# A change to a kernel

A Trainium2 kernel in raw Bass. Each change is traced through the code before it is run; then its result is given, and at the end why.

## The inputs

The reference program's inputs, by name, type and shape:

~~~text
x: float32 [4, 512, 512]
ctx_1024: float32 [4, 512, 256]
mask_BxS2_bf1: bool [4, 512]
L0_attn_Wq_w: float32 [512, 512]
L0_attn_Wq_b: float32 [512]
L0_attn_Wk_w: float32 [32, 512]
L0_attn_Wk_b: float32 [32]
L0_attn_Wv_w: float32 [32, 512]
L0_attn_Wv_b: float32 [32]
L0_xattn_Wq: float32 [128, 256]
L0_xattn_bq: float32 [128]
L0_xattn_Wk: float32 [128, 256]
L0_xattn_bk: float32 [128]
L0_ffn_gate_up_packed: int32 [2816, 64]
L0_ffn_gate_up_scales: float16 [4, 2816]
L0_ffn_down_packed: int32 [512, 176]
L0_ffn_down_scales: float16 [11, 512]
L1_attn_Wqkv_w: float32 [1536, 512]
L1_attn_Wqkv_b: float32 [1536]
L1_attn_out_w: float32 [512, 512]
L1_attn_out_b: float32 [512]
L1_xattn_Wq: float32 [512, 2048]
L1_xattn_Wk: float32 [256, 1024]
L1_xattn_Wv: float32 [256, 1024]
L1_xattn_Wo: float32 [2048, 512]
L1_ffn_Wr: float32 [32, 512]
L1_ffn_U: float32 [32, 512, 16]
L1_ffn_V: float32 [32, 16, 512]
L1_ffn_attr: float32 [32, 32]
L1_ffn_Wa: float32 [1, 32]
~~~

## The kernel

This version passes the check below. Parts that the changes do not touch are left out, as marked.

~~~python
from contextlib import ExitStack
import concourse.bass as bass
from concourse import mybir
P = 128
F32 = mybir.dt.float32
F32R = mybir.dt.float32r
BF16 = mybir.dt.bfloat16
F16 = mybir.dt.float16
I32 = mybir.dt.int32
U32 = mybir.dt.uint32
U8 = mybir.dt.uint8
ALU = mybir.AluOpType
ACT = mybir.ActivationFunctionType
AX = mybir.AxisListType
B, S, D = 4, 512, 512
QT = S // P
T = B * QT
KC = D // P
TOK = B * S
NH, HD = 16, 32
C = 256
CC = C // P
class State:
# ... lines 24 to 29 left out
    def stage(self, build, *args):
        build(self, *args)
        self.nc.all_engine_barrier()
        self.nc.clear_and_free_semaphores(self.taken)
        self.nc.all_engine_barrier()
        self.taken = []
    def sems(self, *names):
        return [self.sem(n) for n in names]
def tensors(nc, stack):
    def sb(name, shape, dt):
        return stack.enter_context(nc.sbuf_tensor(name, shape, dt))
    def ps(name, shape, dt=F32):
        return stack.enter_context(nc.psum_tensor(name, shape, dt))
    return sb, ps
def reached(eng, sem, count):
    if not (isinstance(count, int) and count <= 0):
        eng.wait_ge(sem, count)
def setup(st, x_in):
    nc = st.nc
    x_loaded, zeroed, made = st.sems("x_loaded", "ident_zeroed", "ident_made")
    with nc.Block() as block:
        @block.sync
        def _(sp):
            sp.dma_start(st.x[:], x_in.rearrange("b (q p) d -> p (b q) d", p=P)).then_inc(x_loaded, 16)
            sp.wait_ge(x_loaded, 16)
        @block.gpsimd
        def _(pool):
            pool.memset(st.ident[:], 0.0).then_inc(zeroed, 1)
# ... lines 58 to 64 left out
class Preparation:
    def __init__(self, st, loads, jobs, fills):
        self.st, self.loads, self.jobs, self.fills, self.banks = st, loads, jobs, fills, []
        self.loaded, self.filled, self.turned, self.hi_done, self.lo_done = st.sems(
            "w_loaded", "w_filled", "w_turned", "w_hi", "w_lo")
    def load(self, sp):
        if self.fills:
            sp.wait_ge(self.filled, len(self.fills))
        for dst, src in self.loads:
            sp.dma_start(dst, src, allow_slow_non_contiguous=dst.shape[-1] <= 16).then_inc(self.loaded, 16)
# ... lines 75 to 77 left out
    def turn(self, pe, j):
        sources, hi, lo = self.jobs[j]
        bank = self.banks[j % len(self.banks)]
        if j == 0:
            pe.wait_ge(self.loaded, 16 * len(self.loads))
        if j >= len(self.banks):
            pe.wait_ge(self.lo_done, j - len(self.banks) + 1)
        at = 0
        for s in sources:
            rows, cols = s.shape
            last = pe.transpose(bank[0:cols, at:at + rows], s, self.st.ident[0:rows, 0:rows])
            at += rows
        last.then_inc(self.turned, 1)
# ... lines 91 to 99 left out
    def take_hi(self, act, j):
# ... lines 101 to 103 left out
        act.wait_ge(self.turned, j + 1)
        act.activation(hi, v, ACT.Copy).then_inc(self.hi_done, 1)
    def take_lo(self, dve, j):
# ... lines 107 to 110 left out
        dve.tensor_tensor(lo, v, hi.bitcast(F32), ALU.subtract).then_inc(self.lo_done, 1)
def norm_stats(st, dve, std_ready, var_ready, chain, bn, mv, weights):
    n = [0]
    def link(ins, k=1):
        n[0] += k
        ins.then_inc(chain, 1)
# ... lines 117 to 128 left out
    dve.scalar_tensor_tensor(mv[:, 1, :], mv[:, 5, :], 0.25, mv[:, 6, :], ALU.mult, ALU.add).then_inc(var_ready, 1)
# ... lines 130 to 132 left out
def norm_to_features(st, name, loads=(), jobs=(), fills=()):
    nc = st.nc
    R = 4
    var_ready, std_ready, chain, xn_ready, turned, hi_done, bank_free = st.sems(
        "var_ready", "std_ready", "norm_chain", "xn_ready", "x_turned", "xT_hi_done", "x_bank_free")
    prep = Preparation(st, loads, jobs, fills)
    with ExitStack() as stack:
        sb, ps = tensors(nc, stack)
# ... lines 141 to 143 left out
        bank = [ps(f"{name}_bank{s}", [P, KC, P]) for s in range(R)]
        prep.banks = [ps(f"{name}_w_bank{s}", [P, 512]) for s in range(R)] if jobs else []
        with nc.Block() as block:
            @block.sync
            def _(sp):
                prep.load(sp)
                if loads:
                    sp.wait_ge(prep.loaded, 16 * len(loads))
# ... lines 152 to 155 left out
            def _(dve):
# ... lines 157 to 160 left out
                def normalise(t):
                    if t >= R:
                        dve.wait_ge(bank_free, t - R + 1)
                    dve.tensor_scalar(xn[t % R][:], st.x[:, t, :], mv[:, 3, t:t + 1], mv[:, 4, t:t + 1], ALU.mult,
                                      ALU.add).then_inc(xn_ready, 1)
                for t in range(R - 1):
                    normalise(t)
                for t in range(T):
# ... lines 169 to 171 left out
                    cols = slice(t * P, (t + 1) * P)
                    dve.tensor_tensor(st.xT_lo[:, :, cols], bank[t % R][:], st.xT_hi[:, :, cols].bitcast(F32),
                                      ALU.subtract).then_inc(bank_free, 1)
            @block.scalar
            def _(act):
# ... lines 177 to 180 left out
                for t in range(T):
                    act.wait_ge(turned, t + 1)
                    act.activation(st.xT_hi[:, :, t * P:(t + 1) * P], bank[t % R][:], ACT.Copy).then_inc(hi_done, 1)
            @block.tensor
            def _(pe):
                for j in range(len(jobs)):
                    prep.turn(pe, j)
                for t in range(T):
# ... lines 189 to 191 left out
                    for c in range(KC):
                        last = pe.transpose(bank[t % R][:, c, :], xn[t % R][:, c * P:(c + 1) * P], st.ident[:])
                    last.then_inc(turned, 1)
def project(st, name, wT_hi, wT_lo, bias, kinds, q_dram, k_dram, v, vh):
# ... lines 196 to 201 left out
    rows = vh * HD
    V_LAG = min(NV, 2)
    projected, hi_done, lo_done, vT_ready, v_turned, v_read = st.sems(
        "projected", "hi_done", "lo_done", "vT_ready", "v_turned", "v_read")
    stored = st.sems("stored_0", "stored_1")
    with ExitStack() as stack:
        sb, ps = tensors(nc, stack)
# ... lines 209 to 211 left out
        bank = [ps(f"{name}_bank{s}", [P, S]) for s in range(2)]
        v_bank = ps(f"{name}_v_bank", [P, QT, P])
        with nc.Block() as block:
            @block.tensor
            def _(pe):
                pe.sem_inc(v_turned, 2)
                with pe.Fori(0, B) as b:
                    def turn_v(n):
                        pe.wait_ge(vT_ready, b * NV + n + 3)
                        pe.wait_ge(v_read, b * NV + n + 1)
                        for q in range(QT):
                            last = pe.transpose(v_bank[:, q, :], vT[n % 2][:, q * P:(q + 1) * P], st.ident[:])
                        last.then_inc(v_turned, 1)
                    for f in range(NT):
# ... lines 226 to 232 left out
                        for c in range(KC):
                            for w, m in ((wT_hi, st.xT_hi), (wT_hi, st.xT_lo), (wT_lo, st.xT_hi)):
                                last = pe.matmul(bank[f % 2][:], w[:, c, f * P:(f + 1) * P],
                                                 m[:, c, bass.ds(b * S, S)], start=(n == 0), stop=(n == 3 * KC - 1))
# ... lines 237 to 242 left out
            def _(act):
                act.sem_inc(vT_ready, 2)
                with act.Fori(0, B) as b:
# ... lines 246 to 253 left out
                            act.wait_ge(stored[f % 2], 32 * (b * in_slot[f % 2] + f // 2) + 32)
                            act.activation(hi[f % 2][:], bank[f % 2][:], ACT.Identity,
                                           bias=bias[:, f:f + 1]).then_inc(hi_done, 1)
            @block.vector
            def _(dve):
                dve.sem_inc(lo_done, NQK)
                dve.sem_inc(v_read, 1)
                with dve.Fori(0, B) as b:
                    for f in range(NT):
                        if f >= NQK:
                            n = f - NQK
                            dve.wait_ge(v_turned, b * NV + n + 3)
                            for q in range(QT):
                                last = dve.tensor_copy(v[:, b * QT + q, n * vh:(n + 1) * vh, 0:HD],
                                                       v_bank[:, q, 0:rows].rearrange("p (h d) -> p h d", h=vh))
                            last.then_inc(v_read, 1)
                        else:
                            dve.wait_ge(hi_done, b * NQK + f + 1)
                            dve.scalar_tensor_tensor(lo[f % 2][:], bank[f % 2][:], bias[:, f:f + 1],
                                                     hi[f % 2][:].bitcast(F32), ALU.add, ALU.subtract)\
                                .then_inc(lo_done, 1)
            @block.sync
            def _(sp):
                for s in range(2):
                    sp.sem_inc(stored[s], 32)
                with sp.Fori(0, B) as b:
                    for f in range(NQK):
                        dram, f0 = (q_dram, f) if kinds[f] == "q" else (k_dram, f - kinds.index("k"))
                        n = min(P, dram.shape[1])
                        sp.wait_ge(lo_done, b * NQK + f + 1 + NQK)
                        for part, tile in enumerate((hi, lo)):
                            sp.dma_start(dram[part, f0 * P:f0 * P + n, bass.ds(b * S, S)], tile[f % 2][0:n, :].bitcast(F32))\
                                .then_inc(stored[f % 2], 16)
                for s in range(2):
# ... lines 288 to 294 stand in the diff
    W = 2 * HD
# ... lines 296 to 421 stand in the diff
                    last = pool.memset(w[:], 0.0)
                last.then_inc(vs_cleared, 1)
                pool.wait_ge(vs_cleared, 1)
                for w in vs:
# ... lines 426 to 518 stand in the diff
    st.ident = sb("ident", [P, P], F32)
    st.ident_r = sb("ident_r", [P, P], F32R)
def features(st, stack, name):
    st.xT_hi = sb_tensor(st.nc, stack, f"{name}_xT_hi", [P, KC, TOK], F32R)
    st.xT_lo = sb_tensor(st.nc, stack, f"{name}_xT_lo", [P, KC, TOK], F32R)
def column(v):
    return v.rearrange("(p a) -> p a", a=1)
def layer0_attention(st, Wq_w, Wq_b, Wk_w, Wk_b, Wv_w, Wv_b):
    nc = st.nc
    kinds = ["q"] * KC + ["k", "v"]
    q_dram = nc.dram_tensor("l0_q", (2, D, TOK), F32).ap()
    k_dram = nc.dram_tensor("l0_k", (2, HD, TOK), F32).ap()
    with ExitStack() as outer:
        sb, _ = tensors(nc, outer)
        v = sb("l0_v", [P, T, 1, HD], F32)
        with ExitStack() as stack:
            sb, _ = tensors(nc, stack)
            features(st, stack, "l0")
            wT_hi = sb("l0_wT_hi", [P, KC, len(kinds) * P], F32R)
            wT_lo = sb("l0_wT_lo", [P, KC, len(kinds) * P], F32R)
            bias = sb("l0_bias", [P, len(kinds)], F32)
            with ExitStack() as loading:
                sb, _ = tensors(nc, loading)
                wq = sb("l0_wq", [P, KC, D], F32)
                wkv = sb("l0_wkv", [HD, 2, D], F32)
                loads = [(wq[:], Wq_w.rearrange("(f p) d -> p f d", p=P)),
                         (wkv[:, 0, :], Wk_w), (wkv[:, 1, :], Wv_w),
                         (bias[:, 0:KC], Wq_b.rearrange("(f p) -> p f", p=P)),
                         (bias[0:HD, KC:KC + 1], column(Wk_b)), (bias[0:HD, KC + 1:KC + 2], column(Wv_b))]
                jobs = [([wq[:, f, c * P:(c + 1) * P] for f in range(KC)],
                         wT_hi[:, c, 0:D], wT_lo[:, c, 0:D]) for c in range(KC)]
                jobs += [([wkv[:, n, c * P:(c + 1) * P]], wT_hi[:, c, D + n * P:D + n * P + HD],
                          wT_lo[:, c, D + n * P:D + n * P + HD]) for c in range(KC) for n in range(2)]
                fills = [w[:, :, D:].bitcast(F32) for w in (wT_hi, wT_lo)] + [bias[:, KC:]]
                norm_to_features(st, "l0a", loads, jobs, fills)
            project(st, "l0p", wT_hi, wT_lo, bias, kinds, q_dram, k_dram, v, 1)
        attend(st, "l0s", q_dram, k_dram, v, False, st.x)
def load_context(st, ctx_in, ctxT_hi, ctxT_lo, more_loads, more_jobs, name):
    with ExitStack() as stack:
        sb, _ = tensors(st.nc, stack)
# ... lines 559 to 564 left out
def feature_attention(st, ctx_in, Wq, bq, Wk, bk):
    nc = st.nc
    assert S == D
    with ExitStack() as stack:
        sb, ps = tensors(nc, stack)
# ... lines 570 to 590 left out
        work = [ps(f"fa_work{n}", [P, 512]) for n in range(2)]
        energy = ps("fa_energy", [P, QT, S])
        turn = [ps(f"fa_turn{n}", [P, 512]) for n in range(2)]
        worked, work_read, hi_done, scored, nmax_ready, exp_done, rden_done, prob_ready, turned, att_hi, turn_read = \
            st.sems("worked", "work_read", "hi_done", "scored", "nmax_ready", "exp_done", "rden_done", "prob_ready",
                    "turned", "att_hi", "turn_read")
# ... lines 597 to 600 left out
        with nc.Block() as block:
            @block.tensor
            def _(pe):
# ... lines 604 to 614 left out
                def energies(b):
                    pe.wait_ge(work_read, qk_use(b, 1) + 1)
                    for q in range(QT):
# ... lines 618 to 620 left out
                        last.then_inc(scored, 1)
                def turn_attention(b):
                    pe.wait_ge(prob_ready, b + 1)
                    for k in range(QT):
# ... lines 625 to 629 left out
                        last.then_inc(turned, 1)
# ... lines 631 to 651 left out
            def _(act):
# ... lines 653 to 656 left out
                def exponentials(b):
                    for q in range(QT):
                        act.wait_ge(nmax_ready, QT * b + q + 1)
                        act.activation(prob[:, q, :], energy[:, q, :], ACT.Exp, bias=nmax[:, q:q + 1],
                                       accum_out=den[:, q:q + 1]).then_inc(exp_done, 1)
                take_qk(0)
                exponentials(0)
                for b in range(B):
                    for k in range(QT):
                        act.wait_ge(turned, QT * b + k + 1)
                        act.activation(attT_hi[:, k, :], turn[k % 2][:], ACT.Copy).then_inc(att_hi, 1)
# ... lines 668 to 671 left out
            def _(dve):
                def take_qk(b):
                    for n in range(2):
                        dve.wait_ge(hi_done, 2 * b + n + 1)
                        dve.scalar_tensor_tensor(lo[n][:], work[n][:], bias[:, n:n + 1], hi[n][:].bitcast(F32),
                                                 ALU.add, ALU.subtract).then_inc(work_read, 1)
                def maxima(b):
                    if b:
                        dve.wait_ge(exp_done, QT * b)
                    for q in range(QT):
                        dve.wait_ge(scored, QT * b + q + 1)
                        dve.tensor_reduce(nmax[:, q:q + 1], energy[:, q, :], AX.X, ALU.max, negate=True)\
                            .then_inc(nmax_ready, 1)
                def normalise(b):
                    dve.wait_ge(exp_done, QT * b + QT)
                    if b:
                        dve.wait_ge(prob_ready, b)
                    dve.reciprocal(rden[:], den[:]).then_inc(rden_done, 1)
                    dve.wait_ge(rden_done, b + 1)
                    for q in range(QT):
                        last = dve.tensor_scalar(prob[:, q, :], prob[:, q, :], rden[:, q:q + 1], None, ALU.mult)
                    last.then_inc(prob_ready, 1)
# ... lines 694 to 700 left out
                for b in range(B):
                    for k in range(QT):
                        dve.wait_ge(att_hi, QT * b + k + 1)
                        dve.tensor_tensor(attT_lo[:, k, :], turn[k % 2][:], attT_hi[:, k, :].bitcast(F32),
                                          ALU.subtract).then_inc(turn_read, 1)
# ... lines 706 to 713 left out
def turn_scales(nc, st, scale, gate_up_scales, down_scales, weights):
    NC = scale.shape[2]
    with ExitStack() as stack:
        sb, ps = tensors(nc, stack)
# ... lines 718 to 723 left out
        s32_ready, s_turned = st.sems("s32_ready", "s_turned")
# ... lines 725 to 745 left out
def packed_ffn(st, gate_up_packed, gate_up_scales, down_packed, down_scales):
    nc = st.nc
    I = gate_up_packed.shape[0] // 2
    NC = I // P
    WORDS = D // 8
    MAG, SIGN, BASE = 7 << 22, 1 << 31, 124 << 23
    with ExitStack() as stack:
        sb, ps = tensors(nc, stack)
# ... lines 754 to 756 left out
        scale = sb("ffn_scale", [P, 2, NC, 3, KC], F32)
# ... lines 758 to 774 left out
        turn = [ps(f"ffn_turn{s}", [P, 512]) for s in range(2)]
# ... lines 776 to 778 left out
        mag_in, mag_ready, sgn_ready, csc_ready, f_ready, scaled, w_ready, turned, w_hi, turn_read = st.sems(
            "mag_in", "mag_ready", "sgn_ready", "csc_ready", "f_ready", "scaled", "w_ready", "turned",
            "w_hi", "turn_read")
        gu_done, silu_done, h_ready, h_hi_done, h_lo_done, y_done, y_read, y_zero, sq_done, ms_ready, rms_ready = \
            st.sems("gu_done", "silu_done", "h_ready", "h_hi_done", "h_lo_done", "y_done", "y_read", "y_zero",
# ... lines 784 to 790 left out
        with nc.Block() as block:
# ... lines 792 to 795 left out
            def _(pe):
                def turn_weights(c, n):
# ... lines 798 to 802 left out
                    last.then_inc(turned, 1)
# ... lines 804 to 858 left out
            def _(act):
                act.sem_inc(silu_done, 2)
                def scale_weights(c):
                    act.wait_ge(csc_ready, c + 1)
                    act.wait_ge(f_ready, c + 1)
                    for n in range(3):
                        for k in range(KC):
                            col = n * KC + k
                            last = act.activation(w32[:, n, k * P:(k + 1) * P], w32[:, n, k * P:(k + 1) * P],
                                                  ACT.Identity, bias=csc[:, 1, col:col + 1],
                                                  scale=csc[:, 0, col:col + 1])
                    last.then_inc(scaled, 1)
                def take_hi(c, s, n):
                    act.wait_ge(turned, 3 * c + n + 1)
                    dst = dn_hi[s][:] if n == 2 else gu_hi[s][:, n, :, :].rearrange("p k f -> p (k f)")
                    act.activation(dst, turn[n % 2][:], ACT.Copy).then_inc(w_hi, 1)
# ... lines 875 to 879 left out
                def take_h(c, b):
                    u = B * c + b
                    act.wait_ge(h_ready, u + 3)
                    act.activation(h_hi[b % 2][:], h32[b % 2][:], ACT.Copy).then_inc(h_hi_done, 1)
# ... lines 884 to 912 left out
            def _(dve):
# ... lines 914 to 916 left out
                def unpack(c, part):
                    dst, keep, at = ((mag, MAG, 22), (sgn, SIGN - (1 << 32), 28))[part]
# ... lines 919 to 936 left out
                def values(c):
# ... lines 938 to 1029 left out
        last = eng_pe.transpose(bank[:, c * P:(c + 1) * P], source[:, c * P:(c + 1) * P], ident)
    return last
def layer1_attention(st, Wqkv_w, Wqkv_b, out_w, out_b):
    nc = st.nc
    kinds = ["q"] * KC + ["k"] * KC + ["v"] * KC
    q_dram = nc.dram_tensor("l1_q", (2, D, TOK), F32).ap()
    k_dram = nc.dram_tensor("l1_k", (2, D, TOK), F32).ap()
    with ExitStack() as outer:
        sb, _ = tensors(nc, outer)
# ... lines 1039 to 1062 left out
def sb_tensor(nc, stack, name, shape, dt=F32):
    return stack.enter_context(nc.sbuf_tensor(name, shape, dt))
def output_projection(st, ao, w_hi, w_lo, bias):
    nc = st.nc
    with ExitStack() as stack:
        sb, ps = tensors(nc, stack)
# ... lines 1069 to 1071 left out
        turn = [ps(f"op_turn{s}", [P, D]) for s in range(2)]
        bank = [ps(f"op_bank{s}", [P, D]) for s in range(2)]
        copied, turned, hi_done, lo_done, done, read, biased = st.sems(
# ... lines 1075 to 1143 left out
def routed_mixture(st, Wr, U, V, attr, Wa, out):
    nc = st.nc
    NS, R = Wr.shape[0], U.shape[2]
# ... lines 1147 to 1149 left out
    with ExitStack() as stack:
        sb, ps = tensors(nc, stack)
# ... lines 1152 to 1177 left out
        top = sb("mix_top", [P, T, 8], F32)
# ... lines 1179 to 1205 left out
        with nc.Block() as block:
# ... lines 1207 to 1327 left out
            def _(dve):
# ... lines 1329 to 1378 left out
                for b in range(B):
                    dve.wait_ge(gT_hi_done, b + 1)
                    cols = slice(b * S, (b + 1) * S)
# ... lines 1382 to 1414 left out
def cross_attention(st, ctx_in, mask, Wq, Wk, Wv, Wo):
    nc = st.nc
    HX = 128
# ... lines 1418 to 1421 left out
    scale = HX ** -0.5
    with ExitStack() as stack:
        sb, ps = tensors(nc, stack)
# ... lines 1425 to 1453 left out
        t_bank = [ps(f"xa_t_bank{n}", [P, S]) for n in range(2)]
        o_bank = ps("xa_o_bank", [P, S])
# ... lines 1456 to 1462 left out
            out_done, added = st.sems("scored", "maxed", "exp_done", "clamped", "inverted", "turned", "pT_hi_done",
                                      "pT_lo_done", "weighed", "o_hi_done", "o_lo_done", "out_done", "added")
# ... lines 1465 to 1481 left out
        with nc.Block() as block:
            @block.sync
            def _(sp):
                def load(g):
                    for i, n in enumerate(STAGING):
                        before = g * PIECES + (-1, -2, 0, 1, 2)[i]
                        reached(sp, split, 2 * before + 2 if not (is_first(g) and i < 2) else 0)
                        if i == 0:
                            view = raw[n][:].rearrange("p (n c f) -> p n c f", n=2, c=CC)
                            for m, w in enumerate((Wk, Wv)):
                                sp.dma_start(view[:, m, :, :], w[:, bass.ds(g * HX, HX)]
                                             .rearrange("(c p) f -> p c f", p=P)).then_inc(raw_in[n], 16)
                        elif i < 3:
                            rows = slice((i - 1) * D // 2, i * D // 2)
                            sp.dma_start(raw[n][:].rearrange("p (c f) -> p c f", c=KC // 2),
                                         Wq[rows, bass.ds(g * NR * HX, NR * HX)].rearrange("(c p) f -> p c f", p=P))\
                                .then_inc(raw_in[n], 16)
                        else:
                            sp.dma_start(raw[n][:], Wo[bass.ds((g * NR + i - 3) * HX, HX), :]).then_inc(raw_in[n], 16)
# ... lines 1501 to 1507 left out
            def _(pool):
# ... lines 1509 to 1511 left out
                def split_weights(g):
                    loaded = ((64 * g + 32, 0), (32 * g + 16, 1), (64 * g + 48, 0), (32 * g + 32, 1), (64 * g + 64, 0))
# ... lines 1514 to 1534 left out
            def _(pe):
                def ctx_projection(u, bank, n):
                    cols = bass.ds(u % B * S, S)
# ... lines 1538 to 1553 left out
                def project_q(u, r, part):
                    cols = bass.ds(u % B * S, S)
# ... lines 1556 to 1571 left out
                def score(u, s, r, q):
                    n = NR * u + r
                    if q == 0:
                        pe.wait_ge(q_lo_done, n + 1)
                    reached(pe, maxed, QT * n + q - 1)
                    tile = slice(q * P, (q + 1) * P)
                    products(pe, s_bank[q % 2][:], [(q_hi[r][:, tile], k_hi[s][:]), (q_hi[r][:, tile], k_lo[s][:]),
                                                    (q_lo[r][:, tile], k_hi[s][:])]).then_inc(scored, 1)
# ... lines 1580 to 1587 left out
                def weigh(u, s, r, kt):
                    n = NR * u + r
                    pe.wait_ge(pT_lo_done, QT * n + kt + 1)
                    if kt == 0:
                        reached(pe, o_lo_done, n)
                        pe.wait_ge(v_lo_done, u + 1)
                    keys = slice(kt * HX, (kt + 1) * HX)
                    for m, (v, p_) in enumerate(((v_hi, pT_hi), (v_hi, pT_lo), (v_lo, pT_hi))):
                        last = pe.matmul(o_bank[:], v[s][:, keys], p_[:, kt % (QT - 1), :], start=(kt == 0 and m == 0),
                                         stop=(kt == QT - 1 and m == 2))
                    if kt == 0:
                        last.then_inc(weighed_first, 1)
                    if kt == QT - 1:
                        last.then_inc(weighed, 1)
# ... lines 1602 to 1749 left out
            def _(dve):
# ... lines 1751 to 1759 left out
                def maximum(u, r, q):
                    n = NR * u + r
                    dve.wait_ge(scored, QT * n + q + 1)
                    reached(dve, turned, QT * n)
                    dve.wait_ge(mask_ready, u + 1)
                    dve.sem_inc(maximum_next, 1)
                    dve.tensor_tensor_reduce(prob[:, q, :], s_bank[q % 2][:], mask_bias[:], -scale, -LOW * 1e-5,
                                             ALU.add, ALU.min, nmax[:, q:q + 1]).then_inc(maxed, 1)
# ... lines 1768 to 1845 left out
        st = State(nc, ctx)
# ... lines 1847 to 1854 left out
def kernel(**inputs):
# ... lines 1856 to 1861 left out
    for name in _INS:
        a = _np.ascontiguousarray(inputs[name])
        arrays[f"in_{name}_dram"] = a
        args.append(nc.dram_tensor(f"in_{name}_dram", a.shape, _mybir.dt.from_np(a.dtype), kind="ExternalInput").ap())
    for i, (shape, dtype) in enumerate(_OUTS):
        dt = _mybir.dt.from_np(_np.dtype(dtype))
        args.append(nc.dram_tensor(f"out_{i}_dram", shape, dt, kind="ExternalOutput").ap())
# ... lines 1869 to 1871 left out
~~~

## The check

Each version is built for the chip and then run in the instruction-level simulator with its race detector on. The run must end, and the outputs must be finite and agree with the reference within bounds. A version can fail by a data race, a semaphore race, a deadlock, NaN or inf, wrong values, a read of memory that it has not written, or a refusal by the build. The simulator fills memory that was never written with NaN and refuses most reads of bytes that still belong to an earlier tile.

## Change 1, to the kernel above

~~~diff
--- before.py
+++ after.py
@@ -288,7 +288,7 @@
                     sp.wait_ge(stored[s], 32 * (B * in_slot[s] + 1))
 def attend(st, name, q_dram, k_dram, v, per_head, out):
     nc = st.nc
-    N = B * NH
+    NP = B * NH // 2
     scale = HD ** -0.5
     STK = 3 * HD
     R = 4
@@ -296,126 +296,147 @@
     maxed, max_read, ms_ready, mrow_turned, mrow_ready, scored, exp_done, weighed, oT_ready, turned, o_read = st.sems(
         "maxed", "max_read", "ms_ready", "mrow_turned", "mrow_ready", "scored", "exp_done", "weighed", "oT_ready",
         "turned", "o_read")
-    max_hi_done, rden_done, on_done, ks_made, vs_cleared, vs_made, v_staged, oT_cleared = st.sems(
-        "max_hi_done", "rden_done", "on_done", "ks_made", "vs_cleared", "vs_made", "v_staged", "oT_cleared")
+    max_hi_done, rden_done, on_done, ks_made, vs_cleared, vs_made, v_staged, ms_cleared = st.sems(
+        "max_hi_done", "rden_done", "on_done", "ks_made", "vs_cleared", "vs_made", "v_staged", "ms_cleared")
     loaded = st.sems(*(f"qk_loaded_{s}" for s in range(R)))
     add = out is st.x
+    KN = 2 if per_head else 1
     with ExitStack() as stack:
         sb, ps = tensors(nc, stack)
-        qs, ks = ([sb(f"{name}_{side}{s}", [P, S], F32R) for s in range(R)] for side in "qk")
-        pT = [sb(f"{name}_pT{s}", [P, QT, S], F32) for s in range(R)]
-        mx = sb(f"{name}_mx", [P, QT, 1], F32)
-        ms = [sb(f"{name}_ms{s}", [P, QT, 2], F32R) for s in range(2)]
+        qs = [sb(f"{name}_q{s}", [P, 2, S], F32R) for s in range(R)]
+        ks = [sb(f"{name}_k{s}", [P, KN, S], F32R) for s in range(R)]
+        pT = [sb(f"{name}_pT{s}", [P, 2, QT, S], F32) for s in range(2)]
+        mx = sb(f"{name}_mx", [P, 2, QT], F32)
+        ms = [sb(f"{name}_ms{s}", [P, QT, 2, HD], F32R) for s in range(2)]
         rden = sb(f"{name}_rden", [P, QT, 2, 1], F32)
         warm = sb(f"{name}_warm", [P, 1], F32)
         on = sb(f"{name}_on", [P, QT, 2, HD], F32)
         vs = [sb(f"{name}_vs{s}", [P, QT, 2, W], F32) for s in range(2)]
         oT = sb(f"{name}_oT", [P, S], F32)
-        max_bank = ps(f"{name}_max_bank", [P, 2, S])
-        score_bank = ps(f"{name}_score_bank", [P, QT, S])
+        max_bank = [ps(f"{name}_max_bank{g}", [P, 2, S]) for g in range(2)]
+        score_bank = [ps(f"{name}_score_bank{g}", [P, S]) for g in range(2)]
         o_bank = ps(f"{name}_o_bank", [P, S])
-        m_bank = ps(f"{name}_m_bank", [P, QT, P])
-        o4 = o_bank[:].rearrange("p (q n d) -> p q n d", q=QT, n=2)
+        t_bank = ps(f"{name}_t_bank", [P, S])
+        o4 = t_bank[:].rearrange("p (q n d) -> p q n d", q=QT, n=2)
         def rounds(eng, body):
             for s in range(R):
                 body(s, s)
-            with eng.Fori(1, N // R - 1) as j:
+            with eng.Fori(1, NP // R - 1) as j:
                 for s in range(R):
                     body(R * j + s, s)
             for s in range(R):
-                body(N - R + s, s)
-        def early(i, n):
-            return isinstance(i, int) and i < n
-        def late(i, n):
-            return isinstance(i, int) and i >= N - n
+                body(NP - R + s, s)
+        def early(p, n):
+            return isinstance(p, int) and p < n
+        def late(p, n):
+            return isinstance(p, int) and p >= NP - n
         with nc.Block() as block:
             @block.sync
             def _(sp):
-                def load(i, s):
-                    b, h = i // NH, i % NH
-                    cols, rows = bass.ds(b * S, S), bass.ds(h * HD, HD)
-                    krows = rows if per_head else slice(0, HD)
-                    sp.dma_start(qs[s][0:HD, :].bitcast(F32), q_dram[0, rows, cols]).then_inc(loaded[s], 16)
-                    sp.dma_start(qs[s][HD:3 * HD, :].bitcast(F32), q_dram[:, rows, cols]).then_inc(loaded[s], 16)
-                    sp.dma_start(ks[s][0:2 * HD, :].bitcast(F32), k_dram[:, krows, cols]).then_inc(loaded[s], 16)
-                    sp.dma_start(ks[s][2 * HD:3 * HD, :].bitcast(F32), k_dram[0, krows, cols]).then_inc(loaded[s], 16)
+                def load(p, s):
+                    b, h = p // (NH // 2), p % (NH // 2)
+                    cols, rows = bass.ds(b * S, S), bass.ds(h * W, W)
+                    q_src = q_dram[:, rows, cols].rearrange("t (n d) s -> t d n s", n=2)
+                    k_src = k_dram[:, rows if per_head else slice(0, HD), cols].rearrange("t (n d) s -> t d n s", n=KN)
+                    for dst, part, src in ((qs[s], 0, q_src[0]), (ks[s], 2, k_src[0])):
+                        sp.dma_start(dst[part * HD:part * HD + HD].bitcast(F32), src).then_inc(loaded[s], 16)
+                    for n in range(2):
+                        sp.dma_start(qs[s][(n + 1) * HD:(n + 2) * HD].bitcast(F32), q_src[n]).then_inc(loaded[s], 16)
+                        sp.dma_start(ks[s][n * HD:(n + 1) * HD].bitcast(F32), k_src[n]).then_inc(loaded[s], 16)
                 for s in range(R):
                     load(s, s)
-                with sp.Fori(1, N // R) as j:
+                with sp.Fori(1, NP // R) as j:
                     for s in range(R):
-                        i = R * j + s
-                        sp.wait_ge(scored, 2 * (i - R + 1))
-                        load(i, s)
+                        p = R * j + s
+                        sp.wait_ge(scored, 8 * (p - R + 1))
+                        load(p, s)
             @block.tensor
             def _(pe):
-                def maxes(i, s, half):
-                    if half == 0:
-                        pe.wait_ge(loaded[s], 64 // R * (i - s) + 64)
-                    pe.wait_ge(max_read, 2 * i + half + 1)
-                    for q in range(2):
-                        c = (2 * half + q) * P
-                        last = pe.matmul(max_bank[:, q, :], qs[s][0:STK, c:c + P], ks[s][0:STK, :],
-                                         start=True, stop=True)
-                    last.then_inc(maxed, 1)
-                def max_rows(i, s):
-                    pe.wait_ge(ms_ready, i + 1)
-                    pe.wait_ge(mrow_ready, i + 1)
+                def maximum(p, s, j):
+                    n, q = j // QT, j % QT
+                    if j == 0:
+                        pe.wait_ge(loaded[s], 96 // R * (p - s) + 96)
+                    if q % 2 == 0:
+                        pe.wait_ge(max_read, 4 * p + j // 2 + 1)
+                    ins = pe.matmul(max_bank[q // 2][:, q % 2, :], qs[s][0:STK, n, q * P:(q + 1) * P],
+                                    ks[s][0:STK, n % KN, :], start=True, stop=True)
+                    if q % 2:
+                        ins.then_inc(maxed, 1)
+                def max_rows(p, s):
+                    pe.wait_ge(ms_ready, p + 1)
+                    reached(pe, o_read, p - 2)
                     for q in range(QT):
-                        last = pe.matmul(m_bank[0:2, q, :], ms[s % 2][:, q, :], st.ident_r[:], start=True, stop=True)
+                        last = pe.matmul(t_bank[0:HD + 2, q * P:(q + 1) * P],
+                                         ms[s % 2][:, q, :, :].rearrange("p n w -> p (n w)")[:, 0:HD + 2],
+                                         st.ident_r[:], start=True, stop=True)
                     last.then_inc(mrow_turned, 1)
-                def scores(i, s, half):
-                    pe.wait_ge(mrow_ready, i + 2)
-                    pe.wait_ge(exp_done, 2 * i + half + 1)
-                    for kt in (2 * half, 2 * half + 1):
-                        last = pe.matmul(score_bank[:, kt, :], ks[s][0:STK + 2, kt * P:(kt + 1) * P],
-                                         qs[s][0:STK + 2, :], start=True, stop=True)
-                    last.then_inc(scored, 1)
-                def weigh(i, s, kt):
+                def score(p, s, k):
+                    n, kt = k % 2, k // 2
+                    if k == 0:
+                        pe.wait_ge(mrow_ready, 2 * p + 2)
+                    pe.wait_ge(exp_done, 8 * p + k + 1)
+                    pe.matmul(score_bank[n][:], ks[s][0:STK + 2, n % KN, kt * P:(kt + 1) * P], qs[s][0:STK + 2, n, :],
+                              start=True, stop=True).then_inc(scored, 1)
+                def weigh(p, s, kt):
                     if kt == 0:
-                        pe.wait_ge(v_staged, i // 2 + 1)
-                        pe.wait_ge(o_read, i // 2 + 1)
-                        pe.wait_ge(exp_done, 2 * i + 6)
+                        pe.wait_ge(v_staged, p + 1)
+                        reached(pe, oT_ready, p)
+                    pe.wait_ge(exp_done, 8 * p + 2 * kt + 4)
                     for n in range(2):
-                        last = pe.matmul(o_bank[W * n:W * n + W, :], vs[s // 2][:, kt, n, :], pT[s + n][:, kt, :],
+                        last = pe.matmul(o_bank[W * n:W * n + W, :], vs[s % 2][:, kt, n, :], pT[s % 2][:, n, kt, :],
                                          start=(kt == 0), stop=(kt == QT - 1))
                     if kt == QT - 1:
                         last.then_inc(weighed, 1)
-                def turn(i):
-                    pe.wait_ge(oT_ready, i // 2 + 1)
+                def turn(p):
+                    pe.wait_ge(oT_ready, p + 1)
+                    pe.wait_ge(mrow_ready, 2 * NP if late(p, 2) else 2 * (p + 3))
+                    if late(p, 2):
+                        pe.wait_ge(o_read, p)
                     for q in range(QT):
-                        last = pe.transpose(o_bank[:, q * P:(q + 1) * P], oT[:, q * P:(q + 1) * P], st.ident[:])
+                        last = pe.transpose(t_bank[:, q * P:(q + 1) * P], oT[:, q * P:(q + 1) * P], st.ident[:])
                     last.then_inc(turned, 1)
-                def step(i, s):
-                    ahead = not late(i, 2)
-                    scores(i, s, 0)
-                    scores(i, s, 1)
-                    if ahead:
-                        maxes(i + 2, (s + 2) % R, 0)
-                    if s % 2 and not early(i, 2):
-                        turn(i - 3)
-                    if not late(i, 1):
-                        max_rows(i + 1, (s + 1) % R)
-                    if s % 2 == 0 and not early(i, 2):
-                        for kt in range(QT):
-                            weigh(i - 2, (s - 2) % R, kt)
-                    if ahead:
-                        maxes(i + 2, (s + 2) % R, 1)
-                pe.sem_inc(mrow_turned, 1)
-                for i in range(2):
-                    maxes(i, i, 0)
-                    maxes(i, i, 1)
+                def step(p, s):
+                    ahead, next_rows = not late(p, 2), not late(p, 1)
+                    def m(j):
+                        if ahead:
+                            maximum(p + 2, (s + 2) % R, j)
+                    score(p, s, 0)
+                    m(0)
+                    score(p, s, 1)
+                    m(1)
+                    score(p, s, 2)
+                    m(2)
+                    score(p, s, 3)
+                    m(3)
+                    score(p, s, 4)
+                    if next_rows:
+                        max_rows(p + 1, (s + 1) % R)
+                    m(4)
+                    score(p, s, 5)
+                    m(5)
+                    score(p, s, 6)
+                    score(p, s, 7)
+                    m(6)
+                    m(7)
+                    for kt in range(QT):
+                        weigh(p, s, kt)
+                    if not early(p, 1):
+                        turn(p - 1)
+                for p in range(2):
+                    for j in range(8):
+                        maximum(p, p, j)
                 pe.wait_ge(ks_made, 1)
                 max_rows(0, 0)
                 rounds(pe, step)
-                for kt in range(QT):
-                    weigh(N - 2, R - 2, kt)
-                turn(N - 2)
+                turn(NP - 1)
             @block.gpsimd
             def _(pool):
-                pool.memset(oT[:], 0.0).then_inc(oT_cleared, 1)
-                pool.wait_ge(oT_cleared, 1)
+                for w in ms:
+                    last = pool.memset(w[:].bitcast(F32), 0.0)
+                last.then_inc(ms_cleared, 1)
+                pool.wait_ge(ms_cleared, 1)
                 for s in range(R):
-                    last = pool.memset(ks[s][STK:STK + 2, :].bitcast(F32), 1.0)
+                    last = pool.memset(ks[s][STK:STK + 2].bitcast(F32), 1.0)
                 last.then_inc(ks_made, 1)
                 pool.wait_ge(ks_made, 1)
                 for w in vs:
@@ -426,93 +447,99 @@
                     last = pool.memset(w[:, :, :, HD:HD + 1], 1.0)
                 last.then_inc(vs_made, 1)
                 pool.wait_ge(vs_made, 1)
-                pool.sem_inc(weighed, 2)
-                with pool.Fori(0, N // 4) as j:
+                def stage(p, s):
+                    b, h = p // (NH // 2), p % (NH // 2) * 2
+                    reached(pool, weighed, p - 1)
+                    for n in range(2):
+                        values = v[:, bass.ds(b * QT, QT), bass.ds(h + n, 1) if per_head else slice(0, 1), :]
+                        last = pool.tensor_copy(vs[s][:, :, n:n + 1, 0:HD], values)
+                    last.then_inc(v_staged, 1)
+                for s in range(2):
+                    stage(s, s)
+                with pool.Fori(1, NP // 2) as j:
                     for s in range(2):
-                        p = 2 * j + s
-                        b, h = p // (NH // 2), p % (NH // 2) * 2
-                        pool.wait_ge(weighed, p + 1)
-                        for n in range(2):
-                            values = v[:, bass.ds(b * QT, QT), bass.ds(h + n, 1) if per_head else slice(0, 1), :]
-                            last = pool.tensor_copy(vs[s][:, :, n:n + 1, 0:HD], values)
-                        last.then_inc(v_staged, 1)
+                        stage(2 * j + s, s)
             @block.scalar
             def _(act):
                 act.sem_inc(exp_done, 2)
-                act.sem_inc(mrow_ready, 1)
-                def rows(i, s):
-                    act.wait_ge(mrow_turned, i + 2)
-                    act.activation(qs[s][STK:STK + 2, :], m_bank[0:2, :, :].rearrange("p q c -> p (q c)"),
-                                   ACT.Copy).then_inc(mrow_ready, 1)
-                def take_oT(i):
-                    act.wait_ge(weighed, i // 2 + 3)
-                    act.activation(oT[:], o_bank[:], ACT.Copy).then_inc(oT_ready, 1)
-                def step(i, s):
-                    if s % 2 and not early(i, 2):
-                        take_oT(i - 3)
-                    for half in range(2):
-                        tiles = slice(2 * half, 2 * half + 2)
-                        act.wait_ge(scored, 2 * i + half + 1)
-                        act.wait_ge(weighed, i // 2 + 1)
-                        act.activation(pT[s][:, tiles, :], score_bank[:, tiles, :], ACT.Exp, scale=scale)\
+                def rows(p, s):
+                    act.wait_ge(mrow_turned, p + 1)
+                    for n in range(2):
+                        act.activation(qs[s][STK:STK + 2, n, :], t_bank[HD * n:HD * n + 2, :], ACT.Copy)\
+                            .then_inc(mrow_ready, 1)
+                def step(p, s):
+                    for k in range(8):
+                        n, kt = k % 2, k // 2
+                        act.wait_ge(scored, 8 * p + k + 1)
+                        if k == 0:
+                            reached(act, weighed, p - 1)
+                        act.activation(pT[s % 2][:, n, kt, :], score_bank[n][:], ACT.Exp, scale=scale)\
                             .then_inc(exp_done, 1)
-                    if not late(i, 1):
-                        rows(i + 1, (s + 1) % R)
+                    if not late(p, 1):
+                        rows(p + 1, (s + 1) % R)
                 act.activation(warm[:], st.ident[:, 0:1], ACT.Exp)
-                act.wait_ge(oT_cleared, 1)
                 rows(0, 0)
                 rounds(act, step)
-                take_oT(N - 2)
             @block.vector
             def _(dve):
-                def reduce(i, half):
-                    if half == 0:
-                        reached(dve, ms_ready, i)
-                    dve.wait_ge(maxed, 2 * i + half + 1)
-                    dve.tensor_reduce(mx[:, 2 * half:2 * half + 2, 0], max_bank[:], AX.X, ALU.max)\
+                def reduce(p, h):
+                    if h == 0:
+                        reached(dve, ms_ready, p)
+                    dve.wait_ge(maxed, 4 * p + h + 1)
+                    half = h % 2
+                    dve.tensor_reduce(mx[:, h // 2, 2 * half:2 * half + 2], max_bank[half][:], AX.X, ALU.max)\
                         .then_inc(max_read, 1)
-                def split_max(i, s):
-                    dve.wait_ge(max_read, 2 * i + 3)
-                    reached(dve, mrow_turned, i)
-                    dve.tensor_scalar(ms[s % 2][:, :, 0:1], mx[:], -1.0, None, ALU.mult).then_inc(max_hi_done, 1)
-                    dve.wait_ge(max_hi_done, i + 1)
-                    dve.scalar_tensor_tensor(ms[s % 2][:, :, 1:2], mx[:], -1.0, ms[s % 2][:, :, 0:1].bitcast(F32),
-                                             ALU.mult, ALU.subtract).then_inc(ms_ready, 1)
-                def dest(i):
-                    return out[:, bass.ds(i // NH * QT, QT), bass.ds(i % NH * HD, 2 * HD)]\
+                def split_max(p, s):
+                    dve.wait_ge(max_read, 4 * p + 6)
+                    reached(dve, mrow_turned, p - 1)
+                    if early(p, 1):
+                        dve.wait_ge(ms_cleared, 1)
+                    m = ms[s % 2][:].rearrange("p q n w -> p n q w")
+                    top = mx[:].rearrange("p n (q a) -> p n q a", a=1)
+                    dve.tensor_scalar(m[:, :, :, 0:1], top, -1.0, None, ALU.mult).then_inc(max_hi_done, 1)
+                    dve.wait_ge(max_hi_done, p + 1)
+                    dve.scalar_tensor_tensor(m[:, :, :, 1:2], top, -1.0, m[:, :, :, 0:1].bitcast(F32), ALU.mult,
+                                             ALU.subtract).then_inc(ms_ready, 1)
+                def take_oT(p):
+                    dve.wait_ge(weighed, p + 1)
+                    reached(dve, turned, p)
+                    dve.tensor_copy(oT[:], o_bank[:]).then_inc(oT_ready, 1)
+                def dest(p):
+                    return out[:, bass.ds(p // (NH // 2) * QT, QT), bass.ds(p % (NH // 2) * W, W)]\
                         .rearrange("p q (n d) -> p q n d", n=2)
-                def normalise(i):
-                    pair = i // 2
-                    dve.wait_ge(turned, pair + 1)
+                def normalise(p):
+                    dve.wait_ge(turned, p + 1)
                     dve.reciprocal(rden[:], o4[:, :, :, HD:HD + 1]).then_inc(rden_done, 1)
-                    dve.wait_ge(rden_done, pair + 1)
+                    dve.wait_ge(rden_done, p + 1)
                     if add:
-                        reached(dve, on_done, pair)
-                    dve.tensor_tensor(on[:] if add else dest(i), o4[:, :, :, 0:HD],
+                        reached(dve, on_done, p)
+                    dve.tensor_tensor(on[:] if add else dest(p), o4[:, :, :, 0:HD],
                                       rden[:].to_broadcast([P, QT, 2, HD]), ALU.mult).then_inc(o_read, 1)
-                def add_out(i):
+                def add_out(p):
                     if add:
-                        dve.wait_ge(o_read, i // 2 + 2)
-                        dve.tensor_tensor(dest(i), dest(i), on[:], ALU.add).then_inc(on_done, 1)
-                def step(i, s):
-                    if not late(i, 2):
-                        reduce(i + 2, 0)
-                    if s % 2 and not early(i, 2):
-                        normalise(i - 3)
-                    if not late(i, 2):
-                        reduce(i + 2, 1)
-                        split_max(i + 2, s)
-                    if s % 2 and not early(i, 2):
-                        add_out(i - 3)
-                dve.sem_inc(max_read, 1)
-                dve.sem_inc(o_read, 1)
-                for i in range(2):
-                    reduce(i, 0)
-                    reduce(i, 1)
-                    split_max(i, i)
+                        dve.wait_ge(o_read, p + 1)
+                        dve.tensor_tensor(dest(p), dest(p), on[:], ALU.add).then_inc(on_done, 1)
+                def step(p, s):
+                    if not early(p, 1):
+                        take_oT(p - 1)
+                    if not early(p, 2):
+                        normalise(p - 2)
+                    if not late(p, 2):
+                        for h in range(4):
+                            reduce(p + 2, h)
+                        split_max(p + 2, s)
+                    if not early(p, 2):
+                        add_out(p - 2)
+                dve.sem_inc(max_read, 2)
+                for p in range(2):
+                    for h in range(4):
+                        reduce(p, h)
+                    split_max(p, p)
                 rounds(dve, step)
-                normalise(N - 2)
-                add_out(N - 2)
+                take_oT(NP - 1)
+                for p in range(NP - 2, NP):
+                    normalise(p)
+                    add_out(p)
 def persistent(st):
     sb, _ = tensors(st.nc, st.ctx)
     st.x = sb("x_res", [P, T, D], F32)
~~~

### Trace

1. Hunks in order.
- `NP = B*NH//2` = 32 replaces N = 64: the unit becomes a pair of heads.
- `ms_cleared` replaces `oT_cleared`; `KN` is added.
- `qs` becomes [P,2,S], `ks` [P,KN,S], `pT` two slots of [P,2,QT,S], and `mx` [P,2,QT]. `ms` becomes [P,QT,2,HD].
- PSUM becomes `max_bank` ×2, `score_bank` ×2, `o_bank` and `t_bank`.
- Loads are six DMAs per pair.
- The PE step is interleaved. `t_bank` serves both `max_rows` and `turn`.
- Pool clears `ms` and stages with `reached(weighed, p - 1)`.
- ACT makes eight exps and two row copies per pair.
- DVE takes over `take_oT`, with new reduce, split and normalise counts.

2. Space. PSUM holds `max_bank` 2 × 4 KiB, `score_bank` 2 × 2 KiB, and `o_bank` and `t_bank` 2 KiB each. That is 16 KiB, exactly the eight banks. In SBUF, `qs` is 16 KiB, `ks` 16 or 8 KiB, `pT` unchanged at 32 KiB and `ms` 2 KiB. Growth is about 18 KiB at most. Layer 1's other allocations are left out, so no total can be formed. With x, v and an output of 32 KiB each, the visible sum is near 170 KiB of roughly 208.

3. Loads. Does each part still get the right hi/lo? `q_src` is [2,32,2,512]. Part 0 gets hi, and the loop gives parts 1 and 2 hi and lo, as before. `ks` gets hi, lo, then hi in part 2, so the products stay hi·hi + hi·lo + lo·hi. Shapes are [32,2,512] on both sides, or [32,1,512] for shared k. Increments are 6 × 16 = 96; `96 // R * (p - s) + 96` gives 96 for p=0..3, 192 for p=4..7 and 768 at p=31. Reuse: `scored >= 8 * (p - R + 1)` gives 8 at p=4, meaning all scores of pair 0. PE's earlier maxima on that slot precede those scores in its in-order matmul stream.

4. Max banks. Use u = 4p+h goes to bank h%2, whose previous use is u-2. PE waits `max_read >= 4p + j//2 + 1` = u+1; with the base 2 this is u-1 reduces, which includes u-2. Pair 0, h=0,1 pass on the base, and h=2 waits for 3, one real reduce. DVE waits `maxed >= 4p+h+1`, incremented after the odd q, so both halves of the tensor are written. `split_max` waits 4p+6 = 2 + 4(p+1). `mx` is rewritten only after `reached(ms_ready, p)`. These counts hold.

5. `ms` contents. `max_rows` reads 34 columns: 0,1 for n=0, 32,33 for n=1, and 2..31, which nobody on DVE writes. Could those be NaN? Pool memsets both `ms` slots. DVE waits `ms_cleared` at p=0, and PE waits `ks_made`, which follows Pool's own wait on `ms_cleared`. Each Q7 core runs its share in order and an instruction completes when all cores have, so the last memset's increment covers the first. The memset also lands before DVE's values. Slot reuse waits `mrow_turned >= p-1`, the turn of pair p-2. Views are [P,2,4,1] on both sides; normalise's `tensor_tensor` already has as many free dimensions.

6. Rows. Output `t_bank[0:34]` is M=34 at partition 0. ACT reads partitions 0:2 and 32:34, legal starts, and writes 96:98 for each n. Two increments per pair: `score(p,0)` waits 2p+2, which is right. `qs` rows 96:98 of slot (p+1)%4 were last read by scores of pair p-3; ACT has already seen `scored >= 8p+8`.

7. `t_bank` sharing. Can `max_rows(p+1)` overwrite a turned result before DVE reads it? The latest turn is `turn(p-2)`, and the wait is `o_read >= p-1`, which counts normalise(p-2). In step 2 this is o_read 1 after turn(0). Its earlier row use is closed by score(p,0)'s `mrow_ready` wait. Then `turn(p-1)` in step p waits `mrow_ready >= 2(p+2)`, so rows(p+1) are read. At the tail turn(30) waits 64 and `o_read >= 30`, with no `max_rows` between; turn(31) waits 64 and `o_read >= 31`. Three engines use this bank, and each handover is ordered. That matters because the Trainium skill's PSUM page says colliding accesses of two engines in one bank and quadrant are an error, not a stall.

8. Scores and `pT`. Use 8p+k goes to bank k%2. PE waits `exp_done >= 8p+k+1`, with base 2 that covers use-2. ACT waits `scored >= 8p+k+1`. `weigh(p,kt)` waits 8p+2kt+4 = 2 + 8p + 2(kt+1), so both heads of that kt are done. `pT[s % 2]` reuse: ACT waits `weighed >= p-1`, which is weigh(p-2). `vs` reuse has the same count in `stage`; the first two stages follow `vs_made`.

9. `o_bank` and `oT`. weigh(p) waits `oT_ready >= p`, so take_oT(p-1) has finished reading. take_oT(p) waits `weighed >= p+1` and `turned >= p`, so turn(p-1) has read `oT`. All 128 partitions of `o_bank` are written (0:64, 64:128), so dropping the `oT` memset exposes nothing. `o4` on `t_bank` gives column q·128 + 64n + d, which matches the transposed layout, with the denominator at d=32.

10. Normalise. `o_read` lost its base 1: `add_out(p)` waits p+1, correct. Is `rden` overwritten while normalise(p-1) reads it? The reciprocal waits `turned >= p+1`; turn(p) follows max_rows(p+2), which waited `o_read >= p`. At the tail turn itself waits `o_read >= p`. `on` is guarded by `on_done >= p`. `dest` covers 64 columns per pair, head pairs 0..7 per batch.

11. Deadlock, middle step p. DVE step p starts with take_oT(p-1), needing weigh(p-1), and normalise(p-2), needing turn(p-2). Both are in PE step p-1. PE in step p reaches `max_rows(p+1)` needing `ms_ready >= p+2` (DVE step p-1) and `o_read >= p-1` (DVE step p's head). Then m(4) needs reduce(p+2,0), available after m(1). PE's weigh(p) needs take_oT(p-1), already passed. turn(p-1) needs rows(p+1), issued by ACT after eight exps whose scores precede weigh. Nothing points backward.

12. Deadlock, ends. The prologue reduces interleave with the maxima of pairs 0 and 1, and split_max(0) needs only Pool's first memsets. At the tail, take_oT(31) needs weighed 32 and turned 31; turn(30) needs oT_ready 31 and o_read 30, from DVE step 31. normalise(30) raises o_read to 31, and turn(31) then goes. The Fori trips 1..6 of `rounds` give 4+24+4 = 32 pairs; Pool gives 2+30, and sync 4+28.

13. Weighing. No fault was followed to a failure. The riskiest new access is `turn` and `max_rows` sharing `t_bank`, closed by `reached(pe, o_read, p - 2)` and turn's `mrow_ready` wait with its late case. What remains is SBUF space in the hidden layer 1 code and operand checks on the new views. The forecast is a pass.

Verdict before the run: it passes the check (chance of passing: 87 in 100).

### Result

The version passed the check. It also gave the right result on a Trainium2 chip.

## Why change 1 passed

A near version failed with a data race:

~~~text
PsumBankConflict: PSUM bank conflict (core 0): PE WRITE(l0s_t_bank) and the earlier DVE READ(l0s_t_bank) both use PSUM bank 7, partitions 0-31, and nothing orders them: the earlier instruction is DVE instruction #417 and engine PE is only synchronized with DVE instructions through #415.
Prior Instruction I-2649 : DVE TensorTensor wait:S[on_done_37]>=29 out=[dt.float32@l0s_on_set:[[256, 128], [1, 256]]] in=[dt.float32@l0s_t_bank_set:[[512, 128], [64, 8], [1, 32]], dt.float32@l0s_rden_set:[[8, 128], [1, 8], [0, 32]]] op=AluOpType.mult  update:S[o_read_34]++1
[cut]
~~~

From that version to this one:

~~~diff
--- before.py
+++ after.py
@@ -391,4 +391,6 @@
                     pe.wait_ge(oT_ready, p + 1)
                     pe.wait_ge(mrow_ready, 2 * NP if late(p, 2) else 2 * (p + 3))
+                    if late(p, 2):
+                        pe.wait_ge(o_read, p)
                     for q in range(QT):
                         last = pe.transpose(t_bank[:, q * P:(q + 1) * P], oT[:, q * P:(q + 1) * P], st.ident[:])
~~~

The easiest place to break is the tail of `t_bank`, which carries both the row maxima and the turned output.

In a middle step, `max_rows(p + 1)` runs `reached(pe, o_read, p - 2)` with its own p, so it waits for `o_read` p-1. That covers normalise(p-2) before the bank is written again. `turn(p - 1)` follows it on PE.

The last `max_rows` is for pair 31, in step 30, and it guarantees only `o_read` 29. In step 31 there is none before `turn(30)`. `oT_ready` 31 proves take_oT(30), but DVE issues normalise(29) after that copy. The `mrow_ready` wait of 64 concerns ACT's reads, not DVE's.

The line `pe.wait_ge(o_read, p)` under `late(p, 2)` closes it: turn(30) needs 30 and turn(31) needs 31.

Without that line the near version failed. The DVE TensorTensor waits `on_done_37]>=29`, so it is the multiply of normalise(29), and the PE write is by elimination turn(30). "Only synchronized ... through #415" fits take_oT(30), with the reciprocal between it and #417.

The deciding rule is in the PSUM skill page and the message: two engines' accesses to one bank and quadrant must be ordered.

The trace in hindsight. The forecast was right. Step 7 decided it: it found "turn(30) waits 64 and `o_read >= 30`, with no `max_rows` between", and step 12 showed that these tail waits cannot deadlock. The recounts hold: 16 KiB of PSUM, 96 to 768 for `loaded`, 8p+2kt+4 for `exp_done`, and 4+24+4 = 32 pairs. Step 2 left the layer 1 SBUF total open because its lines are left out, and step 13 left operand checks on the new views. The accepted build settles both for this version, and the chip run gave the right result.

To carry over. When one PSUM bank is shared by two producers and a steady-state wait sits on only one of them, list the last trips where that producer no longer runs. Check that the other producer still waits for the reader's last instruction, not for an earlier one on the same engine.
